# A change to a kernel

A Trainium2 kernel in raw Bass. Each change is traced through the code before it is run; then its result is given, and at the end why.

## The inputs

From the reference program:

~~~python
kernel_name = 'mk_vit_tower_d1_tok_img1024_r4_26cbeb'
~~~

The reference program's inputs, by name, type and shape:

~~~text
x: float32 [32, 3, 112, 112]
L0_tok_W: float32 [256, 768]
L0_tok_b: float32 [256]
L0_attn_w_attn: float32 [256, 768]
L0_attn_w_proj: float32 [256, 256]
L0_attn_lambda_q1: float32 [8]
L0_attn_lambda_q2: float32 [8]
L0_attn_lambda_k1: float32 [8]
L0_attn_lambda_k2: float32 [8]
L0_attn_gamma: float32 [16]
L0_ffn_Wg: float32 [16, 256]
L0_ffn_We_gate: float32 [16, 128, 256]
L0_ffn_We_up: float32 [16, 128, 256]
L0_ffn_We_down: float32 [16, 256, 128]
L0_ffn_Ws_gate: float32 [512, 256]
L0_ffn_Ws_up: float32 [512, 256]
L0_ffn_Ws_down: float32 [256, 512]
L0_ffn_Wsg: float32 [1, 256]
~~~

## The kernel

This version passes the check below. Parts that the changes do not touch are left out, as marked.

~~~python
import math
from contextlib import ExitStack
import concourse.bass as bass
from concourse import mybir
F32 = mybir.dt.float32
F32R = mybir.dt.float32r
BF16 = mybir.dt.bfloat16
I32 = mybir.dt.int32
U32 = mybir.dt.uint32
ALU = mybir.AluOpType
ACT = mybir.ActivationFunctionType
AX = mybir.AxisListType
IMAGES, S, D, PIX = 32, 49, 256, 768
TOK = IMAGES * S
TT = 2 * S
NT = TOK // TT
WTP = 3
KP = PIX // 128
KD = D // 128
HP = 8
VW = 34
VN = 64
SLOT = 64
JT = SLOT + S
IC = JT + 1
NVX = 3
PARTS = 6
QPART = (0, 0, 1, 1, 0, 2)
KPART = (0, 1, 0, 1, 2, 0)
GI = 8
GRP = GI * S
NGRP = TOK // GRP
HALVES = 2 * IMAGES
NQK = 4 * NGRP
FIRST_QK = 6
E, TOPK, HID, SH_HID = 16, 2, 128, 512
BLK = 128
BX = 8
NBLK = (TOK * TOPK + E * (BLK - 1)) // BLK
ROW = D + 1
PADROW = 1 << 20
SH = 8 * S
NSH = TOK // SH
SB = SH_HID // 128
EGU = E * KD * 2 * HID
WE = EGU + E * D
SGU = SB * KD * 2 * HID
WSH = SGU + SB * D
STG = 1024
WSTG = 512
YG = 2
EPS = 1e-5
LAMBDA_INIT = 0.8 - 0.6
BIG = -1e30
C_ID = 0
C_UP = C_ID + 128
C_ONE = C_UP + 128
C_SEL = C_ONE + 128
C_MASK = C_SEL + 128
C_RESET = C_MASK + S
C_IOTA = C_RESET + E * NT
C_BLK = C_IOTA + E
C_TOK = C_BLK + NBLK
C_END = C_TOK + TOPK * NT
def constants():
# ... lines 66 to 73 left out
    c[:, C_RESET:C_RESET + E * NT] = (np.arange(E * NT) % NT != 0)
    c[:, C_IOTA:C_IOTA + E] = np.arange(E)
    c[:, C_BLK:C_BLK + NBLK] = np.arange(NBLK)
    k, i = np.divmod(np.arange(TOPK * NT), NT)
    c[:, C_TOK:C_TOK + TOPK * NT] = k * TOK + i * TT + p[:, None]
    return c
def build(nc, xt, wt, tb, wa, wp, gam, lam, wg, we, wsh, cst, out):
    ctx = ExitStack()
    with ctx:
        V, A, T, G, SP = nc.vector, nc.scalar, nc.tensor, nc.gpsimd, nc.sync
        def sem(name):
            return ctx.enter_context(nc.semaphore(name))
        def bc(ap, shape):
            return ap.broadcast_to(shape)
        slots_x = nc.dram_tensor("slots_x", (NBLK * BLK, ROW), F32, kind="Internal").ap()
        picked = nc.dram_tensor("picked", (TOPK * TOK, D), F32, kind="Internal").ap()
        floor = (nc.sbuf_base + 31) // 32 * 32
        ceiling = nc.sbuf_usable_end // 32 * 32
        class Zone:
            def __init__(self, start, end):
                self.at, self.end = start, end
            def take(self, name, shape, dt=F32):
                size = 2 if dt == BF16 else 4
                for n in shape[1:]:
                    size *= n
                t = nc.alloc_sbuf_tensor_at(name, shape, dt, offset=self.at)
                self.at += (size + 31) // 32 * 32
                assert self.at <= self.end, (name, self.at - self.end)
                return t
        kept = Zone(floor, ceiling)
        keep = kept.take
        cs = keep("cs", [128, C_END])
        ident = cs[:, C_ID:C_ID + 128]
        h = keep("h", [TT, NT, D])
        fc = Zone(kept.at, ceiling)
        xr = [fc.take(f"xr{n}", [128, KP, TT]) for n in range(3)]
        x_h = [fc.take(f"x_h{n}", [128, KP, TT], F32R) for n in range(3)]
        hn2x = keep("hn2x", [TT, NT, ROW])
        assert fc.at <= kept.at
        ids = keep("ids", [TT, TOPK, NT], U32)
        logits = keep("logits", [TT, NT, E + 1])
        mx8 = keep("mx8", [TT, NT, 8])
        ix8 = keep("ix8", [TT, NT, 8], U32)
        slot_u = keep("slot_u", [TT, TOPK, NT], U32)
        w1 = keep("w1", [TT, NT])
        w2 = keep("w2", [TT, NT])
        sig = keep("sig", [TT, NT])
        woff = keep("woff", [1, NBLK // BX + 1, 2 * BX], I32)
        one_bf = keep("one_bf", [128, 128], BF16)
        up_bf = keep("up_bf", [128, 128], BF16)
        euler = keep("euler", [TT, NT])
        inverse_euler = keep("inverse_euler", [TT, NT])
        shared = Zone(kept.at, ceiling)
        fa = Zone(shared.at, ceiling)
        hn2T_h = shared.take("hn2T_h", [128, KD, IMAGES * SLOT], F32R)
        hn2T_l = shared.take("hn2T_l", [128, KD, IMAGES * SLOT], F32R)
        hT_h = fa.take("hT_h", [128, KD, IMAGES, SLOT], F32R)
        hT_l = fa.take("hT_l", [128, KD, IMAGES, SLOT], F32R)
        over = Zone(shared.at, ceiling)
        Qs = [shared.take("Qs0", [112, 2 * HP, GRP], BF16)]
        Ks = [shared.take("Ks0", [112, 2 * HP, GRP], BF16)]
        wsh_h = over.take("wsh_h", [128, WSH], F32R)
        wsh_raw = Zone(over.at, ceiling).take("wsh_raw", [128, WSH])
        wsh_l = over.take("wsh_l", [128, WSH], F32R)
        assert over.at <= shared.at
        early = Zone(shared.at, ceiling)
        ea = early.take
        fb = Zone(early.at, ceiling)
        Qs.append(ea("Qs1", [112, 2 * HP, GRP], BF16))
        Ks.append(ea("Ks1", [112, 2 * HP, GRP], BF16))
        wraw = fb.take("wraw", [128, KP * D])
        war = fb.take("war", [128, KD, 3 * D])
        x_l = [fb.take(f"x_l{n}", [128, KP, TT], F32R) for n in range(3)]
        wpr = fb.take("wpr", [128, 2, D])
        wpg = fb.take("wpg", [128, 2, D])
        assert fb.at <= early.at
        wa_h = ea("wa_h", [128, KD, 3 * D], F32R)
        wa_l = ea("wa_l", [128, KD, 3 * D], F32R)
        wp_h = ea("wp_h", [128, 2, D], F32R)
        wp_l = ea("wp_l", [128, 2, D], F32R)
        wg_sb = ea("wg_sb", [128, KD, E + 1])
        gam_sb = ea("gam_sb", [128, 1])
        lam_sb = ea("lam_sb", [128, 4, 8])
        lamt = ea("lamt", [128, 2, 8])
        lam2 = ea("lam2", [128, 2])
        laml = ea("laml", [128, 2])
        lamd = ea("lamd", [128, 1])
        neglam = ea("neglam", [128, 1])
        wt_h = ea("wt_h", [128, KP, D], F32R)
        wt_l = ea("wt_l", [128, KP, D], F32R)
        hn = [ea(f"hn{n}", [TT, D]) for n in range(2)]
        bias = ea("bias", [TT, D])
        vst = ea("vst", [128, NT, D])
        vx = [ea(f"vx{n}", [JT, 2, HP * VW + VN - VW]) for n in range(NVX)]
        sel_bf = ea("sel_bf", [128, 128], BF16)
        mask_bf = ea("mask_bf", [128, 8, S], BF16)
        pad = ea("pad", [128, ROW])
# ... lines 171 to 180 left out
        Sm = [ea(f"Sm{n}", [128, 4, 2, SLOT]) for n in range(2)]
        PT = [ea(f"PT{n}", [JT, 4, IC]) for n in range(2)]
        on = ea("on", [128, 2, 8, 16])
        att = [ea(f"att{n}", [128, 2, HP, 16]) for n in range(2)]
        sq = ea("sq", [128, 2 * HP, 16])
        ao = ea("ao", [128, 2, HP, 16])
        aT_h = ea("aT_h", [128, 2, 2, S], F32R)
        aT_l = ea("aT_l", [128, 2, 2, S], F32R)
        raw = [ea(f"raw{n}", [128, 2, 8, 17]) for n in range(2)]
        rz = [ea(f"rz{n}", [128, 2, 4, 2]) for n in range(2)]
        ms = ea("ms", [128, 2 * HP])
        ms2 = ea("ms2", [128, 2 * HP])
        lnr = ea("lnr", [128, 2 * HP])
        r0 = ea("r0", [128, 2 * HP])
        nt1 = ea("nt1", [128, 2 * HP])
        nt2 = ea("nt2", [128, 2 * HP])
        nt3 = ea("nt3", [128, 2 * HP])
        rr = ea("rr", [128, 2 * HP])
        st2 = ea("st2", [TT, 6])
        mv2 = ea("mv2", [TT, 2])
        ve2 = ea("ve2", [TT, 1])
        rs2 = ea("rs2", [TT, 1])
        h2T = ea("h2T", [128, KD, TT])
        late = Zone(shared.at, ceiling)
        la = late.take
        sgl = la("sgl", [128, SH])
        hs = la("hs", [128, SH])
        hs_h = [la(f"hs_h{n}", [128, SB, SH], F32R) for n in range(2)]
        hs_l = [la(f"hs_l{n}", [128, SB, SH], F32R) for n in range(2)]
        we_h = la("we_h", [128, EGU], F32R)
        we_raw = Zone(late.at, ceiling).take("we_raw", [128, EGU])
        we_l = la("we_l", [128, EGU], F32R)
        ma = Zone(late.at, ceiling).take
        we_d = la("we_d", [128, E * D])
        ixf = ma("ixf", [TT, TOPK, NT])
        oh = ma("oh", [TT, TOPK, E, NT])
        both = ma("both", [TT, E, NT], BF16)
        cuminc = ma("cuminc", [TT, E, NT])
        cnt = ma("cnt", [TT, E], I32)
        cnts = ma("cnts", [TT, E], I32)
        nblk = ma("nblk", [TT, E])
        cumb = ma("cumb", [TT, E])
        base = ma("base", [TT, E])
        slotf = ma("slotf", [TT, E, NT])
        slot2 = ma("slot2", [TT, E, NT])
        ecmp = ma("ecmp", [1, NBLK, E], BF16)
        slotr = ma("slotr", [TT, TOPK, NT])
        esum = ma("esum", [1, NBLK])
        eid = ma("eid", [1, NBLK // BX, BX])
        dl = ma("dl", [TT, NT])
        ed = ma("ed", [TT, NT])
        ed1 = ma("ed1", [TT, NT])
        ez = ma("ez", [TT, NT])
        ez1 = ma("ez1", [TT, NT])
        ba = Zone(kept.at, shared.at).take
        bx = [ba(f"bx{n}", [BLK, ROW]) for n in range(BX)]
        bxT_h = [ba(f"bxT_h{n}", [128, KD, BLK], F32R) for n in range(4)]
        bxT_l = [ba(f"bxT_l{n}", [128, KD, BLK], F32R) for n in range(4)]
        bsg = [ba(f"bsg{n}", [BLK, HID]) for n in range(2)]
        bh = [ba(f"bh{n}", [BLK, HID]) for n in range(2)]
        bhT = [ba(f"bhT{n}", [HID, BLK]) for n in range(2)]
        by = [ba(f"by{n}", [BLK, D]) for n in range(BX)]
        bid = [ba(f"bid{n}", [BLK, 1], U32) for n in range(BX)]
        ya = Zone(shared.at, ceiling).take
        yt = [ya(f"yt{n}", [TT, TOPK, YG, D]) for n in range(NT // YG)]
        bank = [ctx.enter_context(nc.psum_tensor(f"bank{n}", [128, 512], F32)) for n in range(4)]
        pair = ctx.enter_context(nc.psum_tensor("pair", [128, 2, 512], F32))
        bank += [pair[:, n, :] for n in range(2)]
        bank += [ctx.enter_context(nc.psum_tensor(f"bank{n}", [128, 512], F32)) for n in (6, 7)]
        cst_in = sem("cst_in")
        wt_in = [sem(f"wt_in{n}") for n in range(WTP)]
        wa_in = sem("wa_in")
        wp_in = sem("wp_in")
        small_in, bias_in = sem("small_in"), sem("bias_in")
        x_in = [sem(f"x_in{n}") for n in range(3)]
        init_done = sem("init_done")
        pool_init = sem("pool_init")
        pads_set = sem("pads_set")
        padded, ids_made = sem("padded"), sem("ids_made")
        wt_hi, wt_lo = sem("wt_hi"), sem("wt_lo")
        x_hi, x_lo = sem("x_hi"), sem("x_lo")
        embedded = sem("embedded")
        h_done, h_stats, h_aggr, h_var, h_root = (sem(n) for n in ("h_done", "h_stats", "h_aggr", "h_var", "h_root"))
        hn_done, hn_turned, hT_hi, hT_lo = sem("hn_done"), sem("hn_turned"), sem("hT_hi"), sem("hT_lo")
        wa_hi, wa_lo, wp_g, wp_hi, wp_lo = sem("wa_hi"), sem("wa_lo"), sem("wp_g"), sem("wp_hi"), sem("wp_lo")
        lam_a, lam_b, lam_c, lam_d, lam_e = (sem(f"lam_{n}") for n in "abcde")
        v_made, v_kept = sem("v_made"), sem("v_kept")
        qk_made, part0, rest1, part1, part2 = (sem(n) for n in ("qk_made", "part0", "rest1", "part1", "part2"))
        q_stacked, k_stacked = ([sem(f"{m}_stacked{n}") for n in range(2)] for m in "qk")
        vx_made = sem("vx_made")
        scored, maxed, centred, turned, exped, weighed = (
            sem(n) for n in ("scored", "maxed", "centred", "turned", "exped", "weighed"))
        raw_kept, rz_done, on_done, att_done = (
            sem(n) for n in ("raw_kept", "rz_done", "on_done", "att_done"))
        sq_done, ms_done, ms2_done, ln_done, r0_done, newton = (
            sem(n) for n in ("sq_done", "ms_done", "ms2_done", "ln_done", "r0_done", "newton"))
        ao_done, ao_turned, aT_hi, aT_lo, projected = (
            sem(n) for n in ("ao_done", "ao_turned", "aT_hi", "aT_lo", "projected"))
        h2_done, st2_done, mv2_done, ve2_done, rs2_done = (
            sem(n) for n in ("h2_done", "st2_done", "mv2_done", "ve2_done", "rs2_done"))
        hn2_done, hn2_turned, h2T_done, h2T_hi, h2T_lo = (
            sem(n) for n in ("hn2_done", "hn2_turned", "h2T_done", "h2T_hi", "h2T_lo"))
        gated, logit_done = sem("gated"), sem("logit_done")
        topped = sem("topped")
        gate_diff, slots_known, eids_known, weights_known, routing = (
            sem(n) for n in ("gate_diff", "slots_known", "eids_known", "weights_known", "routing"))
        chosen = sem("chosen")
        counted, e_exp = sem("counted"), sem("e_exp")
        scattered, ids_moved = sem("scattered"), sem("ids_moved")
        wsh_in, we_in, wd_in = sem("wsh_in"), [sem(f"we_in{n}") for n in range(EGU // (2 * STG))], sem("wd_in")
        wsh_hi, wsh_lo, w_hi, w_lo = (sem(n) for n in ("wsh_hi", "wsh_lo", "w_hi", "w_lo"))
        sh_g, sh_u, sh_silu, sh_h, sh_hi, sh_lo, sh_y, sh_acc = (
            sem(n) for n in ("sh_g", "sh_u", "sh_silu", "sh_h", "sh_hi", "sh_lo", "sh_y", "sh_acc"))
        bx_in = [sem(f"bx_in{n}") for n in range(BX)]
        b_turned, b_hi, b_lo, b_gu, b_silu, b_h, b_hturned, b_hT, b_y, b_ykept = (
            sem("b_" + n) for n in ("turned", "hi", "lo", "gu", "silu", "h", "hturned", "hT", "y", "ykept"))
        by_out = [sem(f"by_out{n}") for n in range(BX)]
        id_kept = sem("id_kept")
        y_in = [sem(f"y_in{n}") for n in range(NT // YG)]
        y_scaled, pool_sum, pool_fin = sem("y_scaled"), sem("pool_sum"), sem("pool_fin")
        part_sum, fin_done, fin_out = sem("part_sum"), sem("fin_done"), sem("fin_out")
        def need(eng, s, value):
            if isinstance(value, int) and value <= 0:
                return
            eng.wait_ge(s, value)
        NG, NS = EGU // STG, WSH // WSTG
        DOWN_LAG = 5
        NU = NSH * SB
        assert NU == NT and NG * 2 == NU
        def pipeline(eng, steps, count, mod, lead, lag, peel, begin=None):
            def turn(b, q):
                if begin and q == 0:
                    begin(b)
                for ahead, step in steps:
                    if isinstance(b, int) and not 0 <= b + ahead < count:
                        continue
                    step(b + ahead, (q + ahead) % mod)
            for b in range(-lead, peel):
                turn(b, b % mod)
            with eng.Fori(peel // mod, count // mod - 1) as t:
                for q in range(mod):
                    turn(mod * t + q, q)
            for b in range(count - mod, count + lag):
                turn(b, b % mod)
        def blocks(eng, steps, begin=None):
            pipeline(eng, steps, NBLK, BX, 2, 2, BX, begin)
        DRAINED = 5
        FIRST_SPLIT = 7
        FIN_DVE, FIN_POOL = (0, 1, 3, 4, 6), (2, 5, 7)
        QK_STEP = {7: 0, 8: 1, 9: 2, 10: 3, 13: 4, 14: 5}
        def tile_at(u, lag):
            t, r = divmod(u - lag, 4)
            return t if r == 0 and 0 <= t < NT else None
        def image_at(u, lag):
            i, r = divmod(u - lag, 2)
            return i if r == 0 and 0 <= i < IMAGES else None
        def product_at(u, lag):
            n, r = divmod(u - lag + 4 * FIRST_QK, 4)
            return n if r == 0 and FIRST_QK <= n < NQK else None
        LAST = 4 * (NT - 1) + 24
        def images_of(where):
            return where[:, 0:GI * (S + 1)].rearrange("p (a s) -> p a s", a=GI)[:, :, 0:S]
        def stacks(g):
            return 192 * (g // 2 + 1)
        block = ctx.enter_context(nc.Block())
        @block.sync
        def _(sp):
            def load_x(i):
                sp.dma_start(xr[i % 3][:].rearrange("p k t -> p (k t)"), xt[i * 128:(i + 1) * 128, :]).then_inc(x_in[i % 3], 16)
            load_x(0)
            for n in range(WTP):
                cols = slice(n * KP * D // WTP, (n + 1) * KP * D // WTP)
                sp.dma_start(wraw[:, cols], wt[:, cols]).then_inc(wt_in[n], 16)
            load_x(1)
            sp.dma_start(bias[:], tb.broadcast_to([TT, D])).then_inc(bias_in, 16)
            load_x(2)
            sp.dma_start(cs[:], cst).then_inc(cst_in, 16)
            sp.dma_start(war[:], wa).then_inc(wa_in, 16)
            sp.dma_start(gam_sb[:], gam).then_inc(small_in, 16)
            sp.dma_start(lam_sb[:], lam.broadcast_to([128, 4, 8])).then_inc(small_in, 16)
            sp.dma_start(wg_sb[:], wg).then_inc(small_in, 16)
            sp.dma_start(wpr[:], wp).then_inc(wp_in, 16)
            def stack(g, d):
                m, r = divmod(d, PARTS)
                if d == 0 and g == 1:
                    sp.wait_ge(embedded, NT)
                    sp.wait_ge(wa_lo, 1)
                    sp.wait_ge(wp_lo, 1)
                if d == 0:
                    need(sp, scored, 2 * GI * (g - 1))
                if r == 0:
                    sp.wait_ge(part2, 4 * g + m + 1)
                    sp.wait_ge(part1, 4 * g + m + 1)
                    sp.wait_ge(part0, 4 * g + m + 1)
                part = (QPART, KPART)[m // 2][r]
                at_row = SLOT * (m % 2) + 8 * r
                sp.dma_start((Qs, Ks)[m // 2][g % 2][at_row:at_row + 8, :, :],
                             parts[:, m, part, :]).then_inc((q_stacked, k_stacked)[m // 2][g % 2], 16)
            for g in range(NGRP):
                for d in range(4 * PARTS):
                    stack(g, d)
            sp.wait_ge(scored, 2 * GI * (NGRP - 1))
            sp.dma_start(wsh_raw[:], wsh).then_inc(wsh_in, 16)
            sp.wait_ge(logit_done, NT)
            sp.wait_ge(h2T_lo, NT)
            sp.wait_ge(padded, 16 * NT // 2)
            for n in range(NG // 2):
                cols = slice(n * 2 * STG, (n + 1) * 2 * STG)
                sp.dma_start(we_raw[:, cols], we[:, cols]).then_inc(we_in[n], 16)
            def load_block(b):
                if b >= BX:
                    sp.wait_ge(b_turned, b - BX + 1)
                    sp.wait_ge(id_kept, b - BX + 1)
                sp.dma_start(bx[b % BX][:], slots_x[b * BLK:(b + 1) * BLK, :]).then_inc(bx_in[b % BX], 16)
            sp.wait_ge(eids_known, 3)
            sp.wait_ge(weights_known, 2)
            sp.wait_ge(slots_known, 1)
            sp.dma_start(we_d[:], we[:, EGU:]).then_inc(wd_in, 16)
            sp.wait_ge(sh_u, NU)
            sp.wait_ge(scattered, 16 * TOPK * NT)
            for b in range(NBLK):
                load_block(b)
            for q in range(BX):
                sp.wait_ge(by_out[q], 16 * NBLK // BX)
            for g in FIN_DVE:
                for k in range(TOPK):
                    row0 = k * TOK + g * YG * TT
                    sp.dma_start(yt[g][:, k], picked[row0:row0 + YG * TT, :].rearrange("(t p) d -> p t d", t=YG)).then_inc(y_in[g], 16)
            for n, g in enumerate(FIN_DVE):
                sp.wait_ge(fin_done, YG * (n + 1))
                sp.dma_start(out[g * YG * TT:(g + 1) * YG * TT, :].rearrange("(t p) d -> p t d", t=YG),
                             h[:, g * YG:(g + 1) * YG, :]).then_inc(fin_out, 16)
            sp.wait_ge(fin_out, 16 * NT // YG)
        @block.gpsimd
        def _(pool):
            G.memset(eps_1[:], EPS).then_inc(pool_init, 1)
            G.memset(euler[:], math.e).then_inc(pool_init, 1)
            G.memset(inverse_euler[:], 1.0 / math.e).then_inc(pool_init, 1)
            G.memset(half_neg[:], -0.5).then_inc(pool_init, 1)
            G.memset(three[:], 3.0).then_inc(pool_init, 1)
            G.memset(pad[:, 0:D], 0.0).then_inc(pool_init, 1)
            G.memset(pad[:].bitcast(U32)[:, D:ROW], PADROW).then_inc(pool_init, 1)
            G.memset(woff[:], 0).then_inc(pool_init, 1)
            for n in range(2):
                G.memset(raw[n][:], 1.0).then_inc(pool_init, 1)
            for n in range(NVX):
                G.memset(vx[n][:], 0.0).then_inc(pool_init, 1)
            for n in range(2):
                G.memset(Sm[n][:, :, :, S:SLOT], BIG).then_inc(pool_init, 1)
            def split_lo(i):
                pool.wait_ge(x_hi, i + 1)
                need(pool, embedded, i - 2)
                G.tensor_tensor(x_l[i % 3][:], xr[i % 3][:], x_h[i % 3][:].bitcast(F32), ALU.subtract).then_inc(x_lo, 1)
            def h_inverse_root(i):
                b = i % 2
                pool.wait_ge(h_aggr, i + 1)
                need(pool, hn_done, i - 1)
                G.tensor_tensor(ve1[b][:], mv1[b][:, 1:2], eps_1[0:TT, :], ALU.add).then_inc(h_var, 1)
                pool.wait_ge(h_var, i + 1)
                G.tensor_tensor(rs1[b][:], ve1[b][:], half_neg[0:TT, :], ALU.pow).then_inc(h_root, 1)
            def part_2(n):
                pool.wait_ge(part1, n + 1)
                G.tensor_tensor(parts[:, n % 4, 2, :], rest[:], parts[:, n % 4, 1, :], ALU.subtract).then_inc(part2, 1)
            def step(i):
                if i == 0:
                    split_lo(0)
                    split_lo(1)
                if i - 1 in QK_STEP:
                    part_2(QK_STEP[i - 1])
                if i + 2 < NT:
                    split_lo(i + 2)
                if i < NT:
                    h_inverse_root(i)
            def normalise(i):
                b = i % 2
                pool.wait_ge(rz_done, i + 1)
                need(pool, att_done, i)
                G.tensor_tensor(on[:].rearrange("p b m d -> p (b m) d"), raw[b][:].rearrange("p b m n -> p (b m) n")[:, :, 0:16],
                                bc(rz[b][:].rearrange("p b m j -> p (b m j)").unsqueeze(2), [128, 2 * HP, 16]), ALU.mult).then_inc(on_done, 1)
            def difference(i):
                pool.wait_ge(on_done, i + 1)
                o4 = on[:].rearrange("p b (m j) d -> p (b m) j d", j=2)
                need(pool, ao_done, i // 2 - 1)
                G.tensor_tensor(att[i // 2 % 2][:, i % 2], o4[:, :, 1, :], o4[:, :, 0, :], ALU.add).then_inc(att_done, 1)
            def att_of(t):
                return att[t % 2][:].rearrange("p i h d -> p (i h) d")
            def squares(t):
                pool.wait_ge(att_done, 2 * t + 2)
                need(pool, ms_done, t)
                G.tensor_tensor(sq[:], att_of(t), att_of(t), ALU.mult).then_inc(sq_done, 1)
            def head_norm(t):
                pool.wait_ge(r0_done, t + 1)
                G.tensor_tensor(nt1[:], r0[:], r0[:], ALU.mult).then_inc(newton, 1)
                pool.wait_ge(newton, 4 * t + 1)
                G.tensor_tensor(nt2[:], nt1[:], ms2[:], ALU.mult).then_inc(newton, 1)
                pool.wait_ge(newton, 4 * t + 2)
                G.tensor_tensor(nt3[:], three[:], nt2[:], ALU.subtract).then_inc(newton, 1)
                pool.wait_ge(newton, 4 * t + 3)
                need(pool, ao_done, t)
                G.tensor_tensor(rr[:], r0[:], nt3[:], ALU.mult).then_inc(newton, 1)
                pool.wait_ge(newton, 4 * t + 4)
                need(pool, ao_turned, t)
                G.tensor_tensor(ao[:].rearrange("p i h d -> p (i h) d"), att_of(t),
                                bc(rr[:].unsqueeze(2), [128, 2 * HP, 16]), ALU.mult).then_inc(ao_done, 1)
            def h2_inverse_root(t):
                pool.wait_ge(mv2_done, t + 1)
                need(pool, hn2_done, t)
                G.tensor_tensor(ve2[:], mv2[:, 1:2], eps_1[0:TT, :], ALU.add).then_inc(ve2_done, 1)
                pool.wait_ge(ve2_done, t + 1)
                G.tensor_tensor(rs2[:], ve2[:], half_neg[0:TT, :], ALU.pow).then_inc(rs2_done, 1)
            def h2_low(t):
                pool.wait_ge(h2T_hi, t + 1)
                tok = slice(t * TT, (t + 1) * TT)
                G.tensor_tensor(hn2T_l[:, :, tok], h2T[:], hn2T_h[:, :, tok].bitcast(F32), ALU.subtract).then_inc(h2T_lo, 1)
            padx = slots_x.rearrange("(n p r) d -> n p r d", p=128, r=5)
            def pad_rows(n):
                G.dma_start(padx[n:n + 1].rearrange("a p r d -> (a p) r d"), pad[:].unsqueeze(1).broadcast_to([128, 5, ROW])).then_inc(padded, 16)
# ... lines 498 to 532 left out
            for k in range(TOPK):
# ... lines 534 to 537 left out
                for i in range(NT):
                    G.indirect_dma_start(out=slots_x, out_offset=bass.IndirectOffsetOnAxis(ap=slot_u[:, k, i:i + 1], axis=0),
                                         in_=hn2x[:, i, :], in_offset=None).then_inc(scattered, 16)
            pool.wait_ge(sh_u, NU)
            def keep_id(b):
                q = b % BX
                pool.wait_ge(bx_in[q], 16 * (b // BX + 1))
                need(pool, by_out[q], 16 * (b // BX))
                G.tensor_copy(bid[q][:], bx[q][:].bitcast(U32)[:, D:ROW]).then_inc(id_kept, 1)
            ID_LEAD = 4
            for b in range(ID_LEAD):
                keep_id(b)
            for b in range(NBLK):
                if b + ID_LEAD < NBLK:
                    keep_id(b + ID_LEAD)
                q = b % BX
                pool.wait_ge(b_ykept, b + 1)
                pool.wait_ge(id_kept, b + 1)
                G.indirect_dma_start(out=picked, out_offset=bass.IndirectOffsetOnAxis(ap=bid[q][:], axis=0),
                                     in_=by[q][:], in_offset=None, bounds_check=TOPK * TOK - 1, oob_is_err=False).then_inc(by_out[q], 16)
            pool.wait_ge(sh_acc, NT)
            for n in range(len(FIN_POOL) * YG):
                g, q = FIN_POOL[n // YG], n % YG
                t = g * YG + q
                row = h[:, t:t + 1, :].rearrange("p a n -> p (a n)")
                pool.wait_ge(y_scaled, 2 * n + 1)
                G.tensor_tensor(row, yt[g][:, 0, q, :], row, ALU.add).then_inc(pool_sum, 1)
                pool.wait_ge(pool_sum, n + 1)
                pool.wait_ge(y_scaled, 2 * n + 2)
                G.tensor_tensor(row, yt[g][:, 1, q, :], row, ALU.add).then_inc(pool_fin, 1)
        @block.scalar
        def _(act):
            A.preload_act_table_set("natural_log_exp_and_others")
            def load_x(i):
                act.wait_ge(x_lo, i - 2)
                act.wait_ge(x_hi, i - 2)
                act.dma_start(xr[i % 3][:].rearrange("p k t -> p (k t)"), xt[i * 128:(i + 1) * 128, :]).then_inc(x_in[i % 3], 16)
            def split_x(i):
                act.wait_ge(x_in[i % 3], 16 * (i // 3) + 16)
                need(act, embedded, i - 2)
                A.activation(x_h[i % 3][:], xr[i % 3][:], ACT.Copy).then_inc(x_hi, 1)
# ... lines 579 to 584 left out
            def keep_hT(i):
                act.wait_ge(hn_turned, i + 1)
                A.activation(hT_h[:, :, 2 * i:2 * i + 2, 0:S],
                             bank[4 + i % 2][:, 0:KD * TT].rearrange("p (k a s) -> p k a s", k=KD, a=2), ACT.Copy).then_inc(hT_hi, 1)
            def keep_v(i):
                act.wait_ge(v_made, i + 1)
                A.activation(vst[:, i, :], bank[2 + i % 2][:, 0:D], ACT.Copy).then_inc(v_kept, 1)
            def part_0(n, where):
                m, g = n % 4, n // 4
                act.wait_ge(qk_made, n + 1)
                if g:
                    act.wait_ge((q_stacked, k_stacked)[m // 2][(g - 1) % 2], stacks(g - 1))
                A.activation(parts[:, m, 0, :].rearrange("p (a s) -> p a s", a=GI), images_of(where), ACT.Copy, scale=0.125 if m < 2 else 1.0).then_inc(part0, 1)
            def part_1(n):
                act.wait_ge(rest1, n + 1)
                A.activation(parts[:, n % 4, 1, :], rest[:], ACT.Copy).then_inc(part1, 1)
            def vx_block(i):
                r = SLOT * (i % 2)
                act.wait_ge(pads_set, 2 * NVX)
                act.wait_ge(lam_e, 1)
                act.wait_ge(v_kept, i // 2 + 1)
                need(act, weighed, 2 * (i - NVX) + 2)
                for j in range(2):
                    A.activation(vx[i % NVX][SLOT * j:SLOT * j + S, j, 0:HP * VW].rearrange("p (h t n) -> p h t n", h=HP, t=2)[:, :, :, 0:16],
                                 vst[r:r + S, i // 2, :].rearrange("p (h t n) -> p h t n", h=HP, t=2), ACT.Copy,
                                 scale=neglam[r:r + S, 0:1] if j else 1.0).then_inc(vx_made, 1)
# ... lines 611 to 638 left out
            def shared_silu(v):
                act.wait_ge(sh_g, v + 1)
                need(act, sh_h, v)
                A.activation(sgl[:], bank[2 * v % 4][:, 0:SH], ACT.Silu).then_inc(sh_silu, 1)
            def shared_high(v):
                act.wait_ge(sh_h, v + 1)
                need(act, sh_y, 4 * (v // SB - 1))
                A.activation(hs_h[v // SB % 2][:, v % SB, :], hs[:], ACT.Copy).then_inc(sh_hi, 1)
            SILU_AT = {70: 0, 72: 1, 73: 2, 76: 3, 81: 4}
            HIGH_AT = {72: 0, 73: 1, 75: 2, 77: 3}
            both_halves = pair[:].rearrange("p b (m n) -> p b m n", n=VN)
            def keep_weighed(i):
                b = i % 2
                act.wait_ge(weighed, 2 * i + 2)
                need(act, on_done, i - 1)
                act.wait_ge(pool_init, 15)
                for jj in range(2):
                    r = slice(SLOT * jj, SLOT if jj == 0 else JT)
                    A.activation(raw[b][r], both_halves[r, :, :, 17 * jj:17 * jj + 17], ACT.Copy).then_inc(raw_kept, 1)
            def exp_half(u):
                b = u % 2
                act.wait_ge(turned, u + 1)
                need(act, weighed, u - 1)
                A.activation(PT[b][:].rearrange("p a t -> p (a t)"), bank[2 + b][0:JT, 0:4 * IC], ACT.Exp).then_inc(exped, 1)
# ... lines 663 to 711 left out
            def split_expert(n):
                act.wait_ge(we_in[n // 2], 16)
                A.activation(we_h[:, n * STG:(n + 1) * STG], we_raw[:, n * STG:(n + 1) * STG], ACT.Copy).then_inc(w_hi, 1)
# ... lines 715 to 720 left out
            def block_hi(b, q):
                act.wait_ge(b_turned, b + 1)
                need(act, b_gu, b - 3)
                A.activation(bxT_h[q % 4][:].rearrange("p k t -> p (k t)"), bank[q % 2][:, 0:D], ACT.Copy).then_inc(b_hi, 1)
            def block_silu(b, q):
                par = q % 2
                act.wait_ge(b_gu, b + 1)
                need(act, b_h, b - 1)
                A.activation(bsg[par][:], bank[2 + par][:, 0:HID], ACT.Silu).then_inc(b_silu, 1)
            def block_hT(b, q):
                par = q % 2
                act.wait_ge(b_hturned, b + 1)
                need(act, b_y, b - 1)
                A.activation(bhT[par][:], bank[4 + par][:, 0:BLK], ACT.Copy).then_inc(b_hT, 1)
            blocks(act, [(2, block_hi), (0, block_silu), (-1, block_hT)])
            for q in range(BX):
                act.wait_ge(by_out[q], 16 * NBLK // BX)
            for g in FIN_POOL:
                for k in range(TOPK):
# ... lines 740 to 753 left out
        def _(dve):
            def h_of(i):
                return h[:, i:i + 1, :].rearrange("p a n -> p (a n)")
# ... lines 757 to 768 left out
            def setup(i):
                if i == 1:
                    dve.wait_ge(small_in, 48)
                    V.tensor_tensor(lamt[:], lam_sb[:, 0:2, :], lam_sb[:, 2:4, :], ALU.mult).then_inc(lam_a, 1)
                    dve.wait_ge(lam_a, 1)
                    V.tensor_reduce(lam2[:], lamt[:], AX.X, ALU.add).then_inc(lam_b, 1)
# ... lines 775 to 777 left out
                if i == 2:
                    dve.wait_ge(wp_in, 16)
                    V.tensor_scalar(wpg[:], wpr[:], gam_sb[:], (1.0 - LAMBDA_INIT) / 2, ALU.mult, ALU.mult).then_inc(wp_g, 1)
                if i == 5:
                    dve.wait_ge(lam_c, 1)
# ... lines 783 to 787 left out
                if i == 6:
                    dve.wait_ge(cst_in, 16)
                    V.tensor_copy(sel_bf[:], cs[:, C_SEL:C_SEL + 128]).then_inc(init_done, 1)
                    V.tensor_copy(mask_bf[:], bc(cs[:, C_MASK:C_MASK + S].unsqueeze(1), [128, 8, S])).then_inc(init_done, 1)
                if i == 7:
                    V.tensor_copy(one_bf[:], cs[:, C_ONE:C_ONE + 128]).then_inc(init_done, 1)
                    V.tensor_copy(up_bf[:], cs[:, C_UP:C_UP + 128]).then_inc(init_done, 1)
                if i == NT + 1:
                    dve.wait_ge(x_lo, NT)
                    V.tensor_copy(ids[:].rearrange("p k i -> p (k i)"), cs[0:TT, C_TOK:C_TOK + TOPK * NT]).then_inc(ids_made, 1)
                    V.tensor_copy(hn2x[:].bitcast(U32)[:, :, D], cs[0:TT, C_TOK:C_TOK + NT]).then_inc(ids_made, 1)
            def embed_out(i):
                b = i % 2
                dve.wait_ge(bias_in, 16)
                dve.wait_ge(embedded, i + 1)
                V.tensor_tensor(h_of(i), bank[6 + b][0:TT, 0:D], bias[:], ALU.add).then_inc(h_done, 1)
                dve.wait_ge(h_done, i + 1)
                V.bn_stats(st1[b][:], h_of(i)).then_inc(h_stats, 1)
                dve.wait_ge(h_stats, i + 1)
                V.bn_aggr(mv1[b][:], st1[b][:]).then_inc(h_aggr, 1)
            def norm(i):
                b = i % 2
                dve.wait_ge(h_root, i + 1)
                need(dve, hn_turned, i - 1)
                V.tensor_scalar(hn[b][:], h_of(i), mv1[b][:, 0:1], rs1[b][:], ALU.subtract, ALU.mult).then_inc(hn_done, 1)
            def keep_lo(i):
                dve.wait_ge(hT_hi, i + 1)
                two = slice(2 * i, 2 * i + 2)
                V.tensor_tensor(hT_l[:, :, two, 0:S], bank[4 + i % 2][:, 0:KD * TT].rearrange("p (k a s) -> p k a s", k=KD, a=2),
                                hT_h[:, :, two, 0:S].bitcast(F32), ALU.subtract).then_inc(hT_lo, 1)
            def qk_rest(n, where):
                dve.wait_ge(part0, n + 1)
                need(dve, part2, n)
                V.scalar_tensor_tensor(rest[:].rearrange("p (a s) -> p a s", a=GI), images_of(where), 0.125 if n % 4 < 2 else 1.0,
                                       parts[:, n % 4, 0, :].rearrange("p (a s) -> p a s", a=GI),
                                       ALU.mult, ALU.subtract).then_inc(rest1, 1)
            def step(i):
                if 0 <= i - 3 < NT:
                    keep_lo(i - 3)
                if i - 1 in QK_STEP:
                    n = QK_STEP[i - 1]
                    qk_rest(n, bank[n % 2])
                if 0 <= i - 1 < NT:
                    norm(i - 1)
                if i < NT:
                    embed_out(i)
                setup(i)
            def score_of(u):
                return bank[u % 2][:, 0:8 * S].rearrange("p (m s) -> p m s", m=8)
            def row_max(u):
                dve.wait_ge(scored, u + 1)
                V.tensor_reduce(smax[u % 2][:], score_of(u), AX.X, ALU.max).then_inc(maxed, 1)
            def centre(u):
                b = u % 2
                dve.wait_ge(maxed, u + 1)
                need(dve, turned, u - 1)
                dve.wait_ge(pool_init, 15)
                V.tensor_tensor(Sm[b][:].rearrange("p m j s -> p (m j) s")[:, :, 0:S], score_of(u),
                                bc(smax[b][:].unsqueeze(2), [128, 8, S]), ALU.subtract).then_inc(centred, 1)
            def shared_hidden(v):
                dve.wait_ge(sh_silu, v + 1)
                dve.wait_ge(sh_u, v + 1)
                need(dve, sh_hi, v)
                need(dve, sh_lo, v)
                V.tensor_tensor(hs[:], sgl[:], bank[(2 * v + 1) % 4][:, 0:SH], ALU.mult).then_inc(sh_h, 1)
            def shared_low(v):
                dve.wait_ge(sh_hi, v + 1)
                need(dve, sh_y, 4 * (v // SB - 1))
                V.tensor_tensor(hs_l[v // SB % 2][:, v % SB, :], hs[:], hs_h[v // SB % 2][:, v % SB, :].bitcast(F32), ALU.subtract).then_inc(sh_lo, 1)
            HIDDEN_AT = {71: 0, 73: 1, 74: 2, 76: 3}
            LOW_AT = {72: 0, 74: 1, 75: 2, 77: 3}
            def top2(i):
                dve.wait_ge(logit_done, i + 1)
                V.max(mx8[:, i, :], logits[:, i, 0:E]).then_inc(topped, 1)
                dve.wait_ge(topped, 2 * i + 1)
                V.max_index(ix8[:, i, :], mx8[:, i, :], logits[:, i, 0:E]).then_inc(topped, 1)
            def slot(u):
# ... lines 865 to 876 left out
                if (t := tile_at(u, 15)) is not None:
                    dve.wait_ge(rs2_done, t + 1)
                    V.tensor_scalar(hn2x[:, t, 0:D], h_of(t), mv2[:, 0:1], rs2[:], ALU.subtract, ALU.mult).then_inc(hn2_done, 1)
                if u < HALVES:
                    centre(u)
# ... lines 882 to 890 left out
                if (t := tile_at(u, 8)) is not None:
# ... lines 892 to 894 left out
                    need(dve, newton, 4 * t - 2)
                    V.tensor_scalar(ms2[:], ms[:], 1.0 / 16.0, EPS, ALU.mult, ALU.add).then_inc(ms2_done, 1)
                if u in LOW_AT:
                    shared_low(LOW_AT[u])
                if u in HIDDEN_AT:
                    shared_hidden(HIDDEN_AT[u])
                if (t := tile_at(u, 23)) is not None:
                    top2(t)
            for i in range(NT + 1):
                step(i)
            slot(0)
            for i in range(NT + 1, NT + 4):
                step(i)
            for u in range(1, LAST):
                slot(u)
            dve.wait_ge(topped, 2 * NT)
            done = [0]
            def link(ins):
                done[0] += 1
                ins.then_inc(routing, 1)
                dve.wait_ge(routing, done[0])
            V.tensor_tensor(dl[:], mx8[:, :, 1], mx8[:, :, 0], ALU.subtract).then_inc(gate_diff, 1)
            link(V.tensor_copy(ixf[:], ix8[:, :, 0:TOPK].rearrange("p i k -> p k i")))
            iota = cs[0:TT, C_IOTA:C_IOTA + E]
            for k in range(TOPK):
                link(V.tensor_tensor(oh[:, k], bc(iota.unsqueeze(2), [TT, E, NT]), bc(ixf[:, k:k + 1, :], [TT, E, NT]), ALU.is_equal))
            V.tensor_tensor(both[:], oh[:, 0], oh[:, 1], ALU.add).then_inc(chosen, 1)
            shared_hidden(DRAINED - 1)
            dve.wait_ge(counted, 1)
            tot = bank[7][0:TT, 0:E * NT]
            link(V.tensor_tensor_scan(cuminc[:].rearrange("p e i -> p (e i)"), cs[0:TT, C_RESET:C_RESET + E * NT], tot, 0.0, ALU.mult, ALU.add))
            link(V.tensor_scalar(cnt[:], cuminc[:, :, NT - 1], float(BLK - 1), None, ALU.add))
            link(V.tensor_tensor(cuminc[:].rearrange("p e i -> p (e i)"), cuminc[:].rearrange("p e i -> p (e i)"), tot, ALU.subtract))
            link(V.tensor_scalar(cnts[:], cnt[:], 7, None, ALU.logical_shift_right))
            link(V.tensor_copy(nblk[:], cnts[:]))
            link(V.tensor_tensor_scan(cumb[:], cs[0:TT, C_ONE:C_ONE + E], nblk[:], 0.0, ALU.mult, ALU.add))
            shared_low(DRAINED - 1)
            link(V.tensor_tensor(base[:], cumb[:], nblk[:], ALU.subtract))
            link(V.tensor_tensor(slotf[:].rearrange("p e i -> p (e i)"), bank[6][0:TT, 0:E * NT], cuminc[:].rearrange("p e i -> p (e i)"), ALU.add))
            link(V.scalar_tensor_tensor(slot2[:], bc(base[:].unsqueeze(2), [TT, E, NT]), float(BLK), slotf[:], ALU.mult, ALU.add))
            for k in range(TOPK):
                link(V.tensor_tensor(slotf[:], oh[:, k], slot2[:], ALU.mult))
                link(V.tensor_reduce(slotr[:, k], slotf[:].rearrange("p e i -> p i e"), AX.X, ALU.add))
            V.tensor_copy(slot_u[:], slotr[:]).then_inc(slots_known, 1)
            shared_hidden(DRAINED)
            link(V.tensor_tensor(ecmp[:], bc(cumb[0:1, :].unsqueeze(1), [1, NBLK, E]),
                                 bc(cs[0:1, C_BLK:C_BLK + NBLK].unsqueeze(2), [1, NBLK, E]), ALU.is_le))
            link(V.tensor_reduce(esum[:], ecmp[:], AX.X, ALU.add))
            link(V.tensor_scalar(eid[:].rearrange("p a b -> p (a b)"), esum[:], float(E - 1), None, ALU.min))
            shared_low(DRAINED)
            nq = NBLK // BX
            V.tensor_scalar(woff[:, 0:nq, 0:BX], eid[:], float(KD * 2 * HID), None, ALU.mult).then_inc(eids_known, 1)
            V.tensor_scalar(woff[:, 1:nq + 1, BX:BX + 2], eid[:, :, BX - 2:BX], float(D), None, ALU.mult).then_inc(eids_known, 1)
            V.tensor_scalar(woff[:, 0:nq, BX + 2:2 * BX], eid[:, :, 0:BX - 2], float(D), None, ALU.mult).then_inc(eids_known, 1)
            dve.wait_ge(e_exp, 2)
            link(V.tensor_scalar(ed1[:], ed[:], 1.0, None, ALU.add))
            link(V.reciprocal(w1[:], ed1[:]))
            V.tensor_tensor(w2[:], w1[:], ed[:], ALU.mult).then_inc(weights_known, 1)
            link(V.tensor_scalar(ez1[:], ez[:], 1.0, None, ALU.add))
            V.reciprocal(sig[:], ez1[:]).then_inc(weights_known, 1)
            shared_hidden(DRAINED + 1)
            shared_low(DRAINED + 1)
            def split_expert(n):
                dve.wait_ge(w_hi, n + 1)
                V.tensor_tensor(we_l[:, n * STG:(n + 1) * STG], we_raw[:, n * STG:(n + 1) * STG], we_h[:, n * STG:(n + 1) * STG].bitcast(F32),
                                ALU.subtract).then_inc(w_lo, 1)
            dve.wait_ge(weights_known, 2)
            dve.wait_ge(padded, 16 * NT // 2)
            def shared_down(t):
                dve.wait_ge(sh_y, t + 1)
                V.scalar_tensor_tensor(h_of(t), bank[4 + t % 2][0:TT, 0:D], sig[:, t:t + 1], h_of(t),
                                       ALU.mult, ALU.add).then_inc(sh_acc, 1)
            for v in range(DRAINED, NU + DOWN_LAG):
                if DRAINED + 2 <= v < NU:
                    shared_hidden(v)
                    shared_low(v)
                if 0 <= v - FIRST_SPLIT < NG:
                    split_expert(v - FIRST_SPLIT)
                shared_down(v - DOWN_LAG)
            def block_lo(b, q):
                dve.wait_ge(b_hi, b + 1)
                V.tensor_tensor(bxT_l[q % 4][:].rearrange("p k t -> p (k t)"), bank[q % 2][:, 0:D],
                                bxT_h[q % 4][:].rearrange("p k t -> p (k t)").bitcast(F32), ALU.subtract).then_inc(b_lo, 1)
            def block_h(b, q):
                par = q % 2
                dve.wait_ge(b_silu, b + 1)
                need(dve, b_hturned, b - 1)
                V.tensor_tensor(bh[par][:], bsg[par][:], bank[2 + par][:, HID:2 * HID], ALU.mult).then_inc(b_h, 1)
            def block_keep(b, q):
                dve.wait_ge(b_y, b + 1)
                need(dve, by_out[q], 2 * b - 2 * q)
                V.tensor_copy(by[q][:], bank[6 + q % 2][:, 0:D]).then_inc(b_ykept, 1)
            blocks(dve, [(2, block_lo), (0, block_h), (-2, block_keep)])
            dve.wait_ge(sh_acc, NT)
            for n in range(len(FIN_DVE) * YG):
                g, q = FIN_DVE[n // YG], n % YG
                t = g * YG + q
                dve.wait_ge(y_in[g], 32)
                V.scalar_tensor_tensor(h_of(t), yt[g][:, 0, q, :], w1[:, t:t + 1], h_of(t), ALU.mult, ALU.add).then_inc(part_sum, 1)
                dve.wait_ge(part_sum, n + 1)
                V.scalar_tensor_tensor(h_of(t), yt[g][:, 1, q, :], w2[:, t:t + 1], h_of(t), ALU.mult, ALU.add).then_inc(fin_done, 1)
        @block.tensor
        def _(pe):
            def product(out, pairs):
                n = 3 * len(pairs)
                for m, (lh, ll, rh, rl) in enumerate(pairs):
                    for q, (a, b) in enumerate(((lh, rh), (lh, rl), (ll, rh))):
                        last = T.matmul(out, a, b, start=(3 * m + q == 0), stop=(3 * m + q == n - 1))
                return last
            def embed(i):
                b = i % 2
                pe.wait_ge(x_lo, i + 1)
                need(pe, h_done, i - 1)
                for k in range(KP):
                    if i == 0 and k % (KP // WTP) == 0:
                        pe.wait_ge(wt_lo, k // (KP // WTP) + 1)
                    xh, xl, wh, wl = x_h[i % 3][:, k, :], x_l[i % 3][:, k, :], wt_h[:, k, :], wt_l[:, k, :]
                    for q, (lhs, rhs) in enumerate(((xh, wh), (xh, wl), (xl, wh))):
                        last = T.matmul(bank[6 + b][0:TT, 0:D], lhs, rhs, start=(k == 0 and q == 0), stop=(k == KP - 1 and q == 2))
                last.then_inc(embedded, 1)
            def turn_hn(i):
                b = i % 2
                pe.wait_ge(cst_in, 16)
                pe.wait_ge(hn_done, i + 1)
                need(pe, hT_lo, i - 1)
                for k in range(KD):
                    last = T.transpose(bank[4 + b][:, k * TT:(k + 1) * TT], hn[b][:, k * 128:(k + 1) * 128], ident[0:TT, 0:TT])
                last.then_inc(hn_turned, 1)
            def values(i):
                def tokens(t, k):
                    return t[:, k, 2 * i:2 * i + 2, :].rearrange("p a s -> p (a s)")
                pe.wait_ge(wa_lo, 1)
                pe.wait_ge(init_done, 2)
                pe.wait_ge(hT_lo, i + 1)
                need(pe, v_kept, i - 1)
                product(bank[2 + i % 2][:, 0:D], [(tokens(hT_h, k), tokens(hT_l, k), wa_h[:, k, 2 * D:], wa_l[:, k, 2 * D:])
                                                  for k in range(KD)]).then_inc(v_made, 1)
            def qk(n, where):
                g, m = divmod(n, 4)
                tok = slice(g * GI, (g + 1) * GI)
                w = slice(m * 128, (m + 1) * 128)
                pe.wait_ge(wa_lo, 1)
                pe.wait_ge(hT_lo, min(4 * (g + 1), NT))
                need(pe, rest1, n - 1)
                product(where[:, 0:GI * (S + 1)], [(wa_h[:, k, w], wa_l[:, k, w], hT_h[:, k, tok, 0:S + 1], hT_l[:, k, tok, 0:S + 1])
                                          for k in range(KD)]).then_inc(qk_made, 1)
# ... lines 1041 to 1068 left out
            def turn(u):
                b = u % 2
                pe.wait_ge(centred, u + 1)
                pe.wait_ge(v_kept, NT)
                need(pe, exped, u - 1)
                for m in range(4):
                    last = T.transpose(bank[2 + b][0:JT, m * IC:(m + 1) * IC], Sm[b][0:IC, m].rearrange("p j s -> p (j s)")[:, 0:JT], ident[0:IC, 0:IC])
                last.then_inc(turned, 1)
            def weigh(u):
                b, i = u % 2, u // 2
                pe.wait_ge(exped, u + 1)
                pe.wait_ge(vx_made, 2 * i + 2)
                need(pe, raw_kept, 2 * i)
                for m in range(4):
                    h0 = (4 * b + m) * VW
                    last = T.matmul(bank[4 + b][0:JT, m * 2 * VN:(m + 1) * 2 * VN].rearrange("p (j n) -> p j n", j=2), PT[b][:, m, 0:JT],
                                    vx[i % NVX][:, :, h0:h0 + VN], start=True, stop=True)
                last.then_inc(weighed, 1)
# ... lines 1087 to 1124 left out
            SHARED_AT = {66: (0, 0), 67: (0, 1), 69: (1, 0), 70: (1, 1), 71: (2, 0), 72: (2, 1), 73: (3, 0), 75: (3, 1), 76: (4, 0), 79: (4, 1)}
# ... lines 1126 to 1150 left out
            def shared_down(t):
                c, tt = divmod(t, SB)
                rows = slice(tt * TT, (tt + 1) * TT)
                pe.wait_ge(sh_lo, SB * c + SB)
                need(pe, sh_acc, t - 1)
                product(bank[4 + t % 2][0:TT, 0:D], [(hs_h[c % 2][:, b, rows], hs_l[c % 2][:, b, rows],
                                                      wsh_h[:, SGU + b * D:SGU + (b + 1) * D], wsh_l[:, SGU + b * D:SGU + (b + 1) * D])
                                                     for b in range(SB)]).then_inc(sh_y, 1)
# ... lines 1159 to 1169 left out
            def block_turn(b, q):
                par = q % 2
                pe.wait_ge(bx_in[q], 2 * b + 16 - 2 * q)
                need(pe, b_lo, b - 1)
                for k in range(KD):
                    last = T.transpose(bank[par][:, k * BLK:(k + 1) * BLK], bx[q][:, k * 128:(k + 1) * 128], ident)
                last.then_inc(b_turned, 1)
            offsets = [T.alloc_register(f"offset{n}") for n in range(2 * BX)]
            at = [None] * (2 * BX)
            def expert_weights(b):
                T.load(offsets, woff[:].rearrange("p a n -> p (a n)")[0:1, bass.ds(2 * b, 2 * BX)])
                for n in range(2 * BX):
                    low, high = (0, (E - 1) * KD * 2 * HID) if n < BX else (0, (E - 1) * D)
                    at[n] = T.snap(offsets[n], min_val=low, max_val=high)
            def block_gu(b, q):
                par = q % 2
                e = at[q]
                pe.wait_ge(b_lo, b + 1)
                need(pe, b_h, b - 1)
                product(bank[2 + par][:, 0:2 * HID], [(bxT_h[q % 4][:, k, :], bxT_l[q % 4][:, k, :],
                                                       we_h[:, bass.ds(e + k * 2 * HID, 2 * HID)],
                                                       we_l[:, bass.ds(e + k * 2 * HID, 2 * HID)])
                                                      for k in range(KD)]).then_inc(b_gu, 1)
            def block_hturn(b, q):
                par = q % 2
                pe.wait_ge(b_h, b + 1)
                need(pe, b_hT, b - 1)
                if isinstance(b, int) and b < 2:
                    pe.wait_ge(sh_acc, NT - 1 + b)
                T.transpose(bank[4 + par][:, 0:BLK], bh[par][:], ident).then_inc(b_hturned, 1)
            def block_down(b, q):
                par = q % 2
                e = at[BX + (q + 2) % BX]
                pe.wait_ge(b_hT, b + 1)
                need(pe, b_ykept, b - 1)
                T.matmul(bank[6 + par][:, 0:D], bhT[par][:], we_d[:, bass.ds(e, D)], start=True, stop=True).then_inc(b_y, 1)
            blocks(pe, [(2, block_turn), (0, block_gu), (-1, block_hturn), (-2, block_down)], begin=expert_weights)
def kernel(**inputs):
# ... lines 1208 to 1212 left out
    P_, G_ = 16, 7
# ... lines 1214 to 1219 left out
    def gate_up(w):
        return w.reshape(w.shape[0], 2 * HID, KD, 128).transpose(3, 0, 2, 1).reshape(128, -1)
    arrays = {
# ... lines 1223 to 1227 left out
        "gam": np.tile(a["L0_attn_gamma"], HP).reshape(128, 1),
# ... lines 1229 to 1236 left out
    aps = [nc.dram_tensor(k, v.shape, mb.dt.from_np(v.dtype), kind="ExternalInput").ap() for k, v in arrays.items()]
    aps.append(nc.dram_tensor("out", (TOK, D), F32, kind="ExternalOutput").ap())
# ... lines 1239 to 1242 left out
~~~

## The check

Each version is built for the chip and then run in the instruction-level simulator with its race detector on. The run must end, and the outputs must be finite and agree with the reference within bounds. A version can fail by a data race, a semaphore race, a deadlock, NaN or inf, wrong values, a read of memory that it has not written, or a refusal by the build. The simulator fills memory that was never written with NaN and refuses most reads of bytes that still belong to an earlier tile.

## Change 1, to the kernel above

~~~diff
--- before.py
+++ after.py
@@ -226,6 +226,7 @@
         ecmp = ma("ecmp", [1, NBLK, E], BF16)
         slotr = ma("slotr", [TT, TOPK, NT])
         esum = ma("esum", [1, NBLK])
+        rows = ma("rows", [1, NBLK], I32)
         eid = ma("eid", [1, NBLK // BX, BX])
         dl = ma("dl", [TT, NT])
         ed = ma("ed", [TT, NT])
@@ -298,6 +299,7 @@
         id_kept = sem("id_kept")
         y_in = [sem(f"y_in{n}") for n in range(NT // YG)]
         y_scaled, pool_sum, pool_fin = sem("y_scaled"), sem("pool_sum"), sem("pool_fin")
+        rows_known = sem("rows_known")
         part_sum, fin_done, fin_out = sem("part_sum"), sem("fin_done"), sem("fin_out")
         def need(eng, s, value):
             if isinstance(value, int) and value <= 0:
@@ -387,11 +389,18 @@
             for n in range(NG // 2):
                 cols = slice(n * 2 * STG, (n + 1) * 2 * STG)
                 sp.dma_start(we_raw[:, cols], we[:, cols]).then_inc(we_in[n], 16)
+            regs = [SP.alloc_register(f"row{n}") for n in range(BX)]
+            at = [None] * BX
+            sp.wait_ge(rows_known, 1)
             def load_block(b):
                 if b >= BX:
                     sp.wait_ge(b_turned, b - BX + 1)
                     sp.wait_ge(id_kept, b - BX + 1)
-                sp.dma_start(bx[b % BX][:], slots_x[b * BLK:(b + 1) * BLK, :]).then_inc(bx_in[b % BX], 16)
+                if b % BX == 0:
+                    SP.load(regs, rows[0:1, b:b + BX])
+                    for n in range(BX):
+                        at[n] = SP.snap(regs[n], min_val=0, max_val=(NBLK - 1) * BLK)
+                sp.dma_start(bx[b % BX][:], slots_x[bass.ds(at[b % BX], BLK), :]).then_inc(bx_in[b % BX], 16)
             sp.wait_ge(eids_known, 3)
             sp.wait_ge(weights_known, 2)
             sp.wait_ge(slots_known, 1)
@@ -943,6 +952,7 @@
             link(V.tensor_scalar(eid[:].rearrange("p a b -> p (a b)"), esum[:], float(E - 1), None, ALU.min))
             shared_low(DRAINED)
             nq = NBLK // BX
+            V.tensor_scalar(rows[:], cs[0:1, C_BLK:C_BLK + NBLK], float(BLK), None, ALU.mult).then_inc(rows_known, 1)
             V.tensor_scalar(woff[:, 0:nq, 0:BX], eid[:], float(KD * 2 * HID), None, ALU.mult).then_inc(eids_known, 1)
             V.tensor_scalar(woff[:, 1:nq + 1, BX:BX + 2], eid[:, :, BX - 2:BX], float(D), None, ALU.mult).then_inc(eids_known, 1)
             V.tensor_scalar(woff[:, 0:nq, BX + 2:2 * BX], eid[:, :, 0:BX - 2], float(D), None, ALU.mult).then_inc(eids_known, 1)
~~~

### Trace

1. Hunks in order.
   - Hunk 1 adds `rows`, [1, NBLK] I32, taken by `ma` between `esum` and `eid`.
   - Hunk 2 adds semaphore `rows_known`.
   - Hunk 3, on SP, adds eight registers, a wait `rows_known` >= 1, an `SP.load` of `rows[0:1, b:b + BX]` on every eighth block, snaps, and a source `slots_x[bass.ds(at[b % BX], BLK), :]` for the `bx` load.
   - Hunk 4, on DVE, adds the write of `rows` from `cs` before the `woff` writes, with +1 on `rows_known`.

2. Constants: TT = 98, NT = 16, TOK = 1568. NBLK = (3136 + 16*127)//128 = 5168//128 = 40. The loads happen at b = 0, 8, 16, 24, 32, each inside the 40 columns. The written values are `arange(40) * 128`, 0 to 4992. The maximum allowed is 39*128 = 4992, so the last window is rows 4992 to 5119 of 5120. These are the same rows as before.

3. Is the DVE write legal? `cs[0:1, C_BLK:...]` is F32 in SBUF, [1, 40], and the output is I32 [1, 40] in SBUF. The products are below 2^24, hence exact. `woff` is made the same way from `eid`. The input `cs` was loaded under `cst_in`, which DVE waited on in `setup(6)`. The write has no operand fault.

4. Can the new wait hang? SP waits on `rows_known` after issuing the four `we_raw` loads. DVE reaches the write after `shared_low(DRAINED)`, immediately before `eids_known`, which SP waited for anyway next. No SP instruction between the new wait and `sp.wait_ge(eids_known, 3)` feeds DVE, because `load_block` is only defined there. One producer, one increment, value 1, so no semaphore ambiguity. This closes. The semaphores come to about 156 with the new one.

5. Where do the bytes of `rows` lie? `ma = Zone(late.at, ceiling).take` starts a second zone at `late.at`, and the next line `we_d = la("we_d", [128, E * D])` takes from `late` itself at the same start. So `we_d` covers offsets 0 to 16384 from that point.
   - `ixf` 128, `oh` 2048, `both` 512, `cuminc` 1024: 3712.
   - `cnt`, `cnts`, `nblk`, `cumb`, `base`, 64 each: 4032.
   - `slotf` and `slot2`, 1024 each: 6080.
   - `ecmp` 40*16*2 = 1280: 7360. `slotr` 128: 7488. `esum` 160: 7648.
   - `rows` is 7648 to 7808 on partition 0, inside `we_d`.

   The later `ma` buffers shift by 160 bytes and still fit well under 16384.

6. When is `we_d` written, against when `rows` is read? SP's order is: wait `eids_known` 3, `weights_known` 2, `slots_known` 1; `sp.dma_start(we_d[:], we[:, EGU:]).then_inc(wd_in, 16)`; wait `sh_u` NU; wait `scattered` 512; then `load_block(0)` with `SP.load(regs, rows[0:1, 0:8])`. The DVE write of `rows` precedes the DMA through `rows_known`, so that pair is ordered. The read comes after the DMA's issue. The waits on DVE results protect the old `ma` buffers, whose DVE reads all end before `weights_known` reaches 2; `rows` is the one whose reader comes later.

7. Does anything order that DMA's completion before or after the load? SP never waits on `wd_in`. The Trainium skill's DMA page says that only the full completion semaphore tells that the data has landed; issue from the same queue gives no order. `sh_u` comes from PE's shared up products, which do not need `we_d`, and `scattered` comes from GpSimd's indirect DMAs of `hn2x`. Those lines name no `wd_in`. PE's wait on `wd_in` is not in printed lines (parts near the block setup are left out), though `we_d` is first used in `block_down`. So the first `SP.load` and the DMA write of partition 0, bytes 7648 to 7808, have no printed order.

8. What if the DMA has landed by then? The register gets float bits of expert down weights, read as int32, far above 4992 in magnitude, so an out-of-range row follows. That would be the second face of the same fault. At b = 8 and later the load is also wrong: nothing rewrites `rows`.

9. The old consumer `woff` escapes this since `keep("woff", ...)` lives outside the zone. Other `bx` waits (`b_turned`, `id_kept`) are unchanged.

10. Weighing: the layout puts `rows` under `we_d`, and the sole reader runs after the overwriting DMA is issued without waiting on it. The unordered write and read is met first at block 0 and does not depend on timing for a race detector; a bad address is the alternative if the transfer counts as ordered. The forecast is a data race.

Verdict before the run: it fails with a data race (chance of passing: 3 in 100).

### Result

The version read memory that it had not written, or went out of bounds.

~~~text
RuntimeError: Attempt to read data for sbuf tensor rows_180 (id: 137) accessed memory that's potentially conflicting with
  - we_d_165 (line 99, 
~~~

## Trying a fix

Steps 5 to 7 found this: the refused read of `rows_180` (id 137) is the `SP.load`, and `we_d_165` is the overlay loaded before it; the message is cut after line 99. `rows` needs bytes free until block 32; the tail after `wsh_l` costs no space.

~~~diff
--- before.py
+++ after.py
@@ -136,4 +136,5 @@
         wsh_raw = Zone(over.at, ceiling).take("wsh_raw", [128, WSH])
         wsh_l = over.take("wsh_l", [128, WSH], F32R)
+        rows = over.take("rows", [1, NBLK], I32)
         assert over.at <= shared.at
         early = Zone(shared.at, ceiling)
@@ -227,5 +228,4 @@
         slotr = ma("slotr", [TT, TOPK, NT])
         esum = ma("esum", [1, NBLK])
-        rows = ma("rows", [1, NBLK], I32)
         eid = ma("eid", [1, NBLK // BX, BX])
         dl = ma("dl", [TT, NT])
~~~

`rows` gets 160 of the 512 bytes between the end of `wsh_l` and `shared.at`, so the assert holds and no other zone grows. The `ba` buffers use 28160 of 57856 bytes and stop below it. Its bytes were the tail of `Ks0`, whose last scores precede DVE's write through `scored`. `we_d` and `yt` lie above. The remaining risk is a left-out use of that tail or a fault in the register-addressed loads. Chance of passing: 90 in 100.

The patched version passed the check.

The run confirms that `rows` can be read through the last load, at block 32, once it lies outside `we_d`; the patched version was not run on a chip. The patch cures the fault and adds no wait. It gives up no part of the change, only 160 of the 512 spare bytes below `shared.at`, on bytes that `Ks0` held earlier.

## Why change 1 failed

The deciding rule is the check's own: it refuses most reads of bytes that another tile now holds. Before the change, the waits on DVE's results ahead of the `we_d` DMA sufficed, for no printed line read the scratch later. A chip would be harmed (not run): once the transfer lands, the registers take bits of expert weights as row numbers.

The trace in hindsight. The arithmetic of step 5 and the order in step 6 hold. The false step is step 10, which ranked "the unordered write and read" first and called a bad address the alternative only if the transfer counted as ordered; it did not weigh a refused read at all. The check also "refuses most reads of bytes that still belong to an earlier tile". Between the DMA's issue and the read stand `sp.wait_ge(sh_u, NU)` and `sp.wait_ge(scattered, 16 * TOPK * NT)`. Step 8 came near but foresaw an out-of-range row number taken from the register; the read of `rows` itself was refused. The missing `wd_in` order that step 7 found is real, but it matters only through the overlap: the patched version adds no such order, since `rows` no longer shares those bytes.

To carry over. When a scratch tensor gains a later reader, on any queue, compare that read's place with every write into an overlapping zone; for a DMA, count from its issue. If it is a register load, as `SP.load` is here, and reads another tensor's bytes under its own name, weigh the checker's refused read above a data race.
